# A change to a kernel

A Trainium2 kernel in Tile. Each change is traced through the code before it is run; then its result is given, and at the end why.

## The inputs

From the reference program:

~~~python
kernel_name = 'mk_conv_seq_d2_conv_nchw128_3ca195'
~~~

The reference program's inputs, by name, type and shape:

~~~text
x: float32 [32, 128, 56, 56]
L0_conv_dw_kernel: float32 [128, 1, 7, 7]
L0_conv_dw_bias: float32 [128]
L0_conv_ln_gamma: float32 [128]
L0_conv_ln_beta: float32 [128]
L0_conv_Wg: float32 [128, 8]
L0_conv_bg: float32 [8]
L0_conv_W1: float32 [8, 128, 512]
L0_conv_b1: float32 [8, 512]
L0_conv_W2: float32 [8, 512, 128]
L0_conv_b2: float32 [8, 128]
L0_conv_layer_scale: float32 [128, 1, 1]
L1_conv_w1: float32 [8, 128]
L1_conv_b1: float32 [8]
L1_conv_g1: float32 [8]
L1_conv_be1: float32 [8]
L1_conv_m1: float32 [8]
L1_conv_v1: float32 [8]
L1_conv_wh: float32 [128, 8]
L1_conv_bh: float32 [128]
L1_conv_ww: float32 [128, 8]
L1_conv_bw: float32 [128]
L1_conv_wc: float32 [128, 128, 3, 3]
L1_conv_bc: float32 [128]
L1_conv_g2: float32 [128]
L1_conv_be2: float32 [128]
L1_conv_m2: float32 [128]
L1_conv_v2: float32 [128]
~~~

## The kernel

This version passes the check below. Parts that the changes do not touch are left out, as marked.

~~~python
from contextlib import ExitStack
import concourse.bass as bass
import concourse.tile as tile
from concourse import mybir
from concourse.masks import make_identity
# ... lines 6 to 11 stand in the diff
PSUM = bass.MemoryType.PSUM
DRAM = bass.MemoryType.DRAM
N, C, H, W = 32, 128, 56, 56
HW = H * W
T = N * HW
E = 8
CAP = int(1.25 * T / E)
FF = 4 * C
P = 128
# ... lines 21 to 30 stand in the diff
@with_exitstack
def moe_conv_then_coordatt_kernel(ctx: ExitStack, tc: tile.TileContext, a: dict, out: bass.AP):
# ... lines 33 to 41 stand in the diff
        (eng or nc.sync).dma_start(t, src)
# ... lines 43 to 56 stand in the diff
    beta_bc = load("beta_bc", [P, C], a["ln_beta"].rearrange("c x -> x c").partition_broadcast(P))
    wg = load("wg", [C, E], a["Wg"])
    bg_bc = load("bg_bc", [P, E], a["bg"].partition_broadcast(P))
    proj = const.tile([C, C + E], F32, name="proj")
    nc.vector.tensor_scalar(proj[:, 0:C], ident, -1.0 / C, None, ALU.add)
    logit_c = const.tile([P, E], F32, name="logit_c")
    with tc.tile_pool(name="setup", bufs=1) as sp, tc.tile_pool(name="setup_ps", bufs=1, space=PSUM) as spp:
        wgg = sp.tile([C, E], F32, name="wgg")
        nc.vector.tensor_scalar(wgg, wg, gamma_c, None, ALU.mult)
        pw = spp.tile([C, E], F32, name="pw")
        nc.tensor.matmul(pw, lhsT=proj[:, 0:C], rhs=wgg, start=True, stop=True)
        nc.vector.tensor_copy(proj[:, C : C + E], pw)
        beta_w = sp.tile([C, P], F32, name="beta_w")
        nc.vector.tensor_copy(beta_w, bc(beta_c, [C, P]))
        pb = spp.tile([P, E], F32, name="pb")
        nc.tensor.matmul(pb, lhsT=beta_w, rhs=wg, start=True, stop=True)
        nc.vector.tensor_tensor(logit_c, pb, bg_bc, ALU.add)
    with ExitStack() as st:
        cp1 = st.enter_context(tc.tile_pool(name="dwc", bufs=1))
        xp = st.enter_context(tc.tile_pool(name="dwx", bufs=3))
        wp = st.enter_context(tc.tile_pool(name="dww", bufs=3))
        yp = st.enter_context(tc.tile_pool(name="dwy", bufs=3))
        pp = st.enter_context(tc.tile_pool(name="dwp", bufs=8, space=PSUM))
        K2 = 2 * H
        half = cp1.tile([K2, 2], F32, name="half")
        nc.gpsimd.memset(half, 1.0)
        nc.gpsimd.affine_select(out=half[:, 0:1], in_=half[:, 0:1], compare_op=ALU.is_gt, fill=0.0,
                                base=H, pattern=[[0, 1]], channel_multiplier=-1)
        nc.gpsimd.affine_select(out=half[:, 1:2], in_=half[:, 1:2], compare_op=ALU.is_ge, fill=0.0,
                                base=-H, pattern=[[0, 1]], channel_multiplier=1)
        dwb = cp1.tile([K2, C // 2], F32, name="dwb")
        for c in range(2):
            nc.sync.dma_start(dwb[c * H : (c + 1) * H, :], a["dw_bias"][c : c + 1, :].partition_broadcast(H))
        taps = a["dw_kernel"]
        NB = 4
        NI = N // NB
        for cp in range(C // 2):
            hk = wp.tile([K2, 7, H], F32, tag="hk", name=f"hk{cp}")
            for c in range(2):
                src = bass.AP(taps.tensor, taps.offset + (2 * cp + c) * 7 * WIN, [[1, H], [WIN, 7], [1, H]])
                nc.sync.dma_start(hk[c * H : (c + 1) * H], src)
            xt = xp.tile([K2, N, W], F32, tag="xt", name=f"xt{cp}")
            nc.sync.dma_start(xt, a["x"][:, 2 * cp : 2 * cp + 2].rearrange("n c h w -> (c h) n w"))
            band = wp.tile([K2, 7, 2, H], F32, tag="band", name=f"band{cp}")
            for c in range(2):
                nc.vector.tensor_scalar(band[:, :, c, :], hk[:, :, ::-1], half[:, c : c + 1], None, ALU.mult)
            yt = yp.tile([K2, N, W], F32, tag="yt", name=f"yt{cp}")
            for b in range(NB):
                acc = pp.tile([K2, NI, W], F32, tag="acc", name=f"acc{cp}_{b}")
                im = slice(b * NI, (b + 1) * NI)
                for n, dw in enumerate((3, 0, 1, 2, 4, 5, 6)):
                    s = dw - 3
                    lo, hi = max(0, -s), W - max(0, s)
                    nc.tensor.matmul(
                        acc[:, :, lo:hi],
                        lhsT=band[:, dw].rearrange("p c h -> p (c h)"),
                        rhs=xt[:, im, lo + s : hi + s],
                        start=(n == 0),
                        stop=(n == 6),
                    )
                if b % 2 == 0:
                    nc.scalar.activation(yt[:, im, :], acc, AF.Identity, bias=dwb[:, cp : cp + 1])
                else:
                    nc.vector.tensor_scalar(yt[:, im, :], acc, dwb[:, cp : cp + 1], None, ALU.add)
# ... lines 121 to 137 stand in the diff
            yf = yt.rearrange("c n f -> c (n f)")
            cen = cp1.tile([P, TPP, C + E], F32, tag="cen", name=f"cen{i}")
            for g in range(0, TPP, 3):
                m = min(3, TPP - g)
                ps = pp.tile([P, 3, C + E], F32, tag="ps", name=f"lnps{i}_{g}")
                for j in range(m):
                    nc.tensor.matmul(ps[:, j, :], lhsT=yf[:, (g + j) * P : (g + j + 1) * P], rhs=proj,
                                     start=True, stop=True)
                if (g // 3) % 2 == 0:
# ... lines 147 to 361 stand in the diff
        kp = st.enter_context(tc.tile_pool(name="ck", bufs=4))
        sp = st.enter_context(tc.tile_pool(name="cs", bufs=2))
        op = st.enter_context(tc.tile_pool(name="co", bufs=2))
        ptp = st.enter_context(tc.tile_pool(name="cpt", bufs=2, space=PSUM))
        psp = st.enter_context(tc.tile_pool(name="cps", bufs=1, space=PSUM))
        pcp = st.enter_context(tc.tile_pool(name="cpc", bufs=3, space=PSUM))
        MIP = 8
        def vec(name, n):
            t = cp1.tile([n, 1], F32, name=f"v_{name}")
            nc.sync.dma_start(t, a[name])
            return t
        wc = cp1.tile([C, 9, C], F32, name="wc")
        nc.sync.dma_start(wc, a["wc"])
        w1t = cp1.tile([C, MIP], F32, name="w1t")
        nc.sync.dma_start(w1t, a["w1"])
        wht = cp1.tile([MIP, C], F32, name="wht")
        nc.sync.dma_start(wht, a["wh"])
        wwt = cp1.tile([MIP, C], F32, name="wwt")
        nc.sync.dma_start(wwt, a["ww"])
        for t in (wht, wwt):
            nc.vector.tensor_scalar(t, t, 1.0 / 6.0, None, ALU.mult)
        bh, bw = vec("bh", C), vec("bw", C)
        def folded(g, be, mean, v, b, n):
            vg, vb, vm, vv, vbias = (vec(x, n) for x in (g, be, mean, v, b))
            s = cp1.tile([n, 1], F32, name=f"s_{g}")
            o = cp1.tile([n, 1], F32, name=f"o_{g}")
            mh = cp1.tile([n, 1], F32, name=f"mh_{g}")
            nc.gpsimd.memset(mh, -0.5)
            nc.vector.tensor_scalar(s, vv, 1e-5, None, ALU.add)
            nc.gpsimd.tensor_tensor(s, s, mh, ALU.pow)
            nc.vector.tensor_tensor(s, s, vg, ALU.mult)
            nc.vector.tensor_tensor(o, vbias, vm, ALU.subtract)
            nc.vector.tensor_tensor(o, o, s, ALU.mult)
            nc.vector.tensor_tensor(o, o, vb, ALU.add)
            return s, o
        s1, o1 = folded("g1", "be1", "m1", "v1", "b1m", MIP)
        s2, o2 = folded("g2", "be2", "m2", "v2", "bc", C)
        pads = []
        for k in range(4):
            t = cp1.tile([C, H + 2, W + 2], F32, name=f"pad{k}")
            nc.gpsimd.memset(t, 0.0)
            pads.append(t)
        QT = 7
        L = H + W
        def load_pair(i):
            x1 = xp.tile([C, 2, HW], F32, tag="x1", name=f"x1_{i}")
            nc.sync.dma_start(x1, a["x"][2 * i : 2 * i + 2].rearrange("n c h w -> c n (h w)"))
            return x1
# ... lines 410 to 426 stand in the diff
                pt = ptp.tile([C, 4 * P], F32, tag="pt", name=f"cpt{i}_{q}_{g}")
                for j in range(n):
                    nc.tensor.transpose(pt[:, j * P : (j + 1) * P], xn[:, g + j, :], ident)
                cols = slice((q * QT + g) * P, (q * QT + g + n) * P)
                nc.vector.tensor_tensor(xf[:, cols], pt[:, 0 : n * P], xf[:, cols], ALU.add)
        def attend(i, im, x1):
            img = x1[:, im, :].rearrange("c (h w) -> c h w", h=H)
            nm = f"{i}_{im}"
            qs = sp.tile([C, L, 4], F32, tag="qs", name=f"qs{nm}")
            nc.vector.tensor_reduce(qs[:, 0:H, :], img.rearrange("c h (q v) -> c h q v", q=4), AX.X, ALU.add)
            nc.vector.tensor_reduce(qs[:, H:L, :], img.rearrange("c (q v) w -> c w q v", q=4), AX.X, ALU.add)
            ab = sp.tile([C, L], F32, tag="ab", name=f"ab{nm}")
            sm = sp.tile([C, L], F32, tag="sm", name=f"sm{nm}")
            nc.vector.tensor_tensor(ab, qs[:, :, 0], qs[:, :, 1], ALU.add)
            nc.vector.tensor_tensor(sm, qs[:, :, 2], qs[:, :, 3], ALU.add)
            nc.vector.tensor_tensor(sm, sm, ab, ALU.add)
            nc.vector.tensor_scalar(sm, sm, 1.0 / 56, None, ALU.mult)
            nc.vector.scalar_tensor_tensor(sm, ab, 1.0 / 28, sm, ALU.mult, ALU.add)
            nc.vector.scalar_tensor_tensor(sm, qs[:, :, 0], 1.0 / 14, sm, ALU.mult, ALU.add)
            py = psp.tile([MIP, L], F32, tag="py", name=f"cpy{nm}")
            nc.tensor.matmul(py, lhsT=w1t, rhs=sm, start=True, stop=True)
            z = sp.tile([MIP, L], F32, tag="z", name=f"z{nm}")
            r = sp.tile([MIP, L], F32, tag="r", name=f"r{nm}")
            nc.vector.tensor_scalar(z, py, s1, o1, ALU.mult, ALU.add)
            nc.vector.tensor_scalar(r, z, 3.0, 0.0, ALU.add, ALU.max)
            nc.vector.scalar_tensor_tensor(z, r, 6.0, z, ALU.min, ALU.mult)
            ah = sp.tile([C, H], F32, tag="ah", name=f"ah{nm}")
            aw = sp.tile([C, W], F32, tag="aw", name=f"aw{nm}")
            ph = psp.tile([C, H], F32, tag="ph", name=f"cph{nm}")
            pw = psp.tile([C, W], F32, tag="pw", name=f"cpw{nm}")
            nc.tensor.matmul(ph, lhsT=wht, rhs=z[:, 0:H], start=True, stop=True)
            nc.tensor.matmul(pw, lhsT=wwt, rhs=z[:, H:L], start=True, stop=True)
            nc.scalar.activation(ah, ph, AF.Sigmoid, bias=bh)
            nc.scalar.activation(aw, pw, AF.Sigmoid, bias=bw)
            pad = pads[(2 * i + im) % 4]
            inner = pad[:, 1 : H + 1, 1 : W + 1]
            nc.vector.tensor_tensor(img, img, bc(aw.unsqueeze(1), [C, H, W]), ALU.mult)
            nc.vector.tensor_tensor(inner, img, bc(ah.unsqueeze(2), [C, H, W]), ALU.mult)
        RC = 8
        def conv(i, im, chunks, ot):
            pad = pads[(2 * i + im) % 4]
            for ch in chunks:
                pc = pcp.tile([C, RC, W], F32, tag="pc", name=f"pc{i}_{im}_{ch}")
                for t in range(9):
                    dh, dw = divmod(t, 3)
                    nc.tensor.matmul(pc, lhsT=wc[:, t, :], rhs=pad[:, ch * RC + dh : ch * RC + dh + RC, dw : dw + W],
                                     start=(t == 0), stop=(t == 8))
                nc.scalar.activation(ot[:, ch * RC : (ch + 1) * RC, :], pc, AF.Silu, bias=o2, scale=s2)
        NCH = H // RC
        NQ = TPP // QT
        last = None
        for i in range(NPAIR + 1):
            x1 = load_pair(i) if i < NPAIR else None
            todo = []
            if last is not None:
                for im in range(2):
                    ot = op.tile([C, H, W], F32, tag="ot", name=f"ot{last}_{im}")
                    todo += [(last, im, ch, ot) for ch in range(NCH)]
            def some(n):
                for pi, im, ch, ot in todo[:n]:
                    conv(pi, im, [ch], ot)
                    if ch == NCH - 1:
                        nc.scalar.dma_start(out[2 * pi + im], ot)
                del todo[:n]
            for q in range(NQ):
                if x1 is not None:
                    combine(i, q, x1)
                    if q == (NQ - 1) // 2:
                        attend(i, 0, x1)
                    if q == NQ - 1:
                        attend(i, 1, x1)
                some(2)
            last = i
def _layout(np, v):
    k = np.zeros((C, 7, WIN), np.float32)
    k[:, :, H - 4 : H + 3] = v["L0_conv_dw_kernel"][:, 0].transpose(0, 2, 1)
    col = lambda x: x.reshape(-1, 1)
    return {
        "x": v["x"],
        "dw_kernel": k,
        "dw_bias": v["L0_conv_dw_bias"].reshape(C // 2, 2).T,
# ... lines 508 to 512 left out
        "b1": v["L0_conv_b1"].reshape(E, FF // P, P).transpose(2, 0, 1),
        "W2": v["L0_conv_W2"],
        "b2": v["L0_conv_b2"],
        "layer_scale": v["L0_conv_layer_scale"].reshape(1, C),
        "w1": v["L1_conv_w1"].T,
# ... lines 518 to 522 left out
        "wh": v["L1_conv_wh"].T,
        "bh": col(v["L1_conv_bh"]),
        "ww": v["L1_conv_ww"].T,
        "bw": col(v["L1_conv_bw"]),
        "wc": v["L1_conv_wc"].transpose(1, 2, 3, 0).reshape(C, 9, C),
        "bc": col(v["L1_conv_bc"]),
# ... lines 529 to 533 left out
def kernel(**inputs):
# ... lines 535 to 541 left out
    for name, v in _layout(_np, {k: _np.asarray(x) for k, x in inputs.items()}).items():
        v = _np.ascontiguousarray(v)
        arrays[f"in_{name}"] = v
        args[name] = nc.dram_tensor(f"in_{name}", v.shape, _mybir.dt.from_np(v.dtype), kind="ExternalInput").ap()
# ... lines 546 to 550 left out
~~~

## The check

Each version is built for the chip and then run in the instruction-level simulator with its race detector on. The run must end, and the outputs must be finite and agree with the reference within bounds. A version can fail by a data race, a semaphore race, a deadlock, NaN or inf, wrong values, a read of memory that it has not written, or a refusal by the build. The simulator fills memory that was never written with NaN and refuses most reads of bytes that still belong to an earlier tile. Tile gives a tile its slot at its first write; tiles of one tag take their slots in the order in which the code first writes them, while other ready work may be reordered; a deadlock over slots is found when the kernel is built. The race detector takes semaphore waits and drains, with what follows from them, as order. Queue order serves between TensorE's matmuls and transposes, except in the row-tile case below; on another engine it does not order a compute instruction's write after an earlier compute instruction's read, whatever the distance. It also counts as data races, when nothing orders them, two engines on one PSUM bank and 32-partition quadrant, reads included; two matmuls from different row tiles of one tiling mode into one bank and quadrant; and two Pool instructions in which different Q7 cores both read or both write the same 16 partitions, the cores being counted from each operand's start partition. A wait on an engine's compute instruction covers its earlier compute instructions. Most reads of SBUF or PSUM bytes last written under another tensor's name are refused, padding included.

## Change 1, to the kernel above

~~~diff
--- before.py
+++ after.py
@@ -6,6 +6,8 @@
 from concourse._compat import with_exitstack
 F32 = mybir.dt.float32
 I32 = mybir.dt.int32
+U16 = mybir.dt.uint16
+F16 = mybir.dt.float16
 AF = mybir.ActivationFunctionType
 ALU = mybir.AluOpType
 AX = mybir.AxisListType
@@ -21,10 +23,10 @@
 NT = T // P
 NPAIR = N // 2
 TPP = 2 * HW // P
-EC = E * CAP
-GP = 112
-GB = CAP // GP
+ST = -(-CAP // P)
 BLK = 4
+RW = C + E
+KB = 8
 WIN = 2 * H - 1
 def bc(ap, shape):
     return ap.to_broadcast(shape)
@@ -33,9 +35,8 @@
     nc = tc.nc
     dram = ctx.enter_context(tc.tile_pool(name="dram", bufs=1, space=DRAM))
     y_d = dram.tile([N, C, HW], F32, name="y_d")
-    xn_d = dram.tile([T, C], F32, name="xn_d")
-    yf_d = dram.tile([EC + 1, C], F32, name="yf_d")
-    ids_d = dram.tile([EC + 2 * T, 1], I32, name="ids_d")
+    xn_d = dram.tile([T + P, RW], F32, name="xn_d")
+    acc_d = dram.tile([T + P, C], F32, name="acc_d")
     const = ctx.enter_context(tc.tile_pool(name="const", bufs=1))
     def load(name, shape, src, eng=None):
         t = const.tile(list(shape), F32, name=name)
@@ -43,14 +44,10 @@
         return t
     ident = const.tile([P, P], F32, name="ident")
     make_identity(nc, ident)
-    g1_all = const.tile([P, NT], F32, name="g1_all")
-    g2_all = const.tile([P, NT], F32, name="g2_all")
-    gi1 = const.tile([P, NT], I32, name="gi1")
-    gi2 = const.tile([P, NT], I32, name="gi2")
-    zeros = const.tile([P, EC // P], I32, name="zeros")
-    nc.gpsimd.memset(zeros, 0)
-    nc.scalar.dma_start(ids_d[0:EC].rearrange("(p n) x -> p (n x)", p=P), zeros)
-    nc.scalar.dma_start(yf_d[EC : EC + 1, :], zeros[0:1, 0:C].bitcast(F32))
+    zeros = const.tile([P, RW], F32, name="zeros")
+    nc.gpsimd.memset(zeros, 0.0)
+    nc.scalar.dma_start(xn_d[T : T + P, :], zeros)
+    nc.scalar.dma_start(acc_d[T : T + P, :], zeros[:, 0:C])
     gamma_c = load("gamma_c", [C, 1], a["ln_gamma"])
     beta_c = load("beta_c", [C, 1], a["ln_beta"])
     gamma_bc = load("gamma_bc", [P, C], a["ln_gamma"].rearrange("c x -> x c").partition_broadcast(P))
@@ -121,17 +118,53 @@
             nc.scalar.dma_start(
                 y_d[:, 2 * cp : 2 * cp + 2, :].rearrange("n c (h w) -> (c h) n w", h=H), yt
             )
-    lg_stack = ExitStack()
-    lgp = lg_stack.enter_context(tc.tile_pool(name="lgp", bufs=1))
-    lg = lgp.tile([P, E, NT], F32, name="lg")
+    pr_stack = ExitStack()
+    prp = pr_stack.enter_context(tc.tile_pool(name="prp", bufs=1))
+    prio = prp.tile([P, E, NT], F32, name="prio")
     with ExitStack() as st:
         yp = st.enter_context(tc.tile_pool(name="lny", bufs=2))
         cp1 = st.enter_context(tc.tile_pool(name="lnc", bufs=2))
         xp = st.enter_context(tc.tile_pool(name="lnx", bufs=2))
-        sp = st.enter_context(tc.tile_pool(name="lns", bufs=3))
+        sp = st.enter_context(tc.tile_pool(name="lns", bufs=2))
         pp = st.enter_context(tc.tile_pool(name="lnp", bufs=8, space=PSUM))
         mhalf = sp.tile([P, TPP], F32, name="mhalf", bufs=1)
         nc.gpsimd.memset(mhalf, -0.5)
+        rank_e = sp.tile([P, E], F32, name="rank_e", bufs=1)
+        for e in range(E):
+            nc.gpsimd.memset(rank_e[:, e : e + 1], float(E - e))
+        by_e = [P, TPP, E]
+        def over_tokens(x):
+            return bc(x.unsqueeze(1), by_e)
+        def over_experts(x):
+            return bc(x.unsqueeze(2), by_e)
+        def gates(i, l, xn):
+            small = lambda n: sp.tile([P, TPP], F32, tag=n, name=f"{n}{i}")
+            t = sp.tile(by_e, F32, tag="gt", name=f"gt{i}")
+            oh = [sp.tile(by_e, F32, tag=f"oh{k}", name=f"oh{k}_{i}") for k in range(2)]
+            m = [small(f"m{k}") for k in range(2)]
+            mx, w0, w1 = small("mx"), small("w0"), small("w1")
+            for k in range(2):
+                nc.vector.tensor_reduce(m[k], l, AX.X, ALU.max)
+                nc.vector.tensor_tensor(t, l, over_experts(m[k]), ALU.is_equal)
+                nc.gpsimd.tensor_tensor(t, t, over_tokens(rank_e), ALU.mult)
+                nc.vector.tensor_reduce(mx, t, AX.X, ALU.max)
+                nc.vector.tensor_tensor(oh[k], over_tokens(rank_e), over_experts(mx), ALU.is_equal)
+                if k == 0:
+                    nc.vector.scalar_tensor_tensor(l, oh[0], -3.0e38, l, ALU.mult, ALU.add)
+            nc.vector.tensor_tensor(mx, m[1], m[0], ALU.subtract)
+            nc.scalar.activation(mx, mx, AF.Exp)
+            nc.vector.tensor_scalar(mx, mx, 1.0, None, ALU.min)
+            nc.vector.tensor_scalar(m[0], mx, 1.0, None, ALU.add)
+            nc.vector.reciprocal(w0, m[0])
+            nc.vector.tensor_scalar(w0, w0, 0.5, 1.0, ALU.max, ALU.min)
+            nc.vector.tensor_tensor(w1, mx, w0, ALU.mult)
+            nc.gpsimd.tensor_tensor(t, oh[0], oh[1], ALU.add)
+            nc.vector.tensor_tensor(
+                prio[:, :, i * TPP : (i + 1) * TPP].rearrange("p e t -> p t e"), t, over_experts(w0), ALU.mult
+            )
+            nc.vector.tensor_tensor(t, oh[0], over_experts(w0), ALU.mult)
+            nc.gpsimd.tensor_tensor(oh[1], oh[1], over_experts(w1), ALU.mult)
+            nc.vector.tensor_tensor(xn[:, :, C : C + E], t, oh[1], ALU.add)
         for i in range(NPAIR):
             yt = yp.tile([C, 2, HW], F32, tag="yt", name=f"lnyt{i}")
             nc.sync.dma_start(yt, y_d[2 * i : 2 * i + 2].rearrange("n c f -> c n f"))
@@ -147,215 +180,271 @@
                     nc.scalar.copy(cen[:, g : g + m, :], ps[:, 0:m, :])
                 else:
                     nc.vector.tensor_copy(cen[:, g : g + m, :], ps[:, 0:m, :])
-            xn = xp.tile([P, TPP, C], F32, tag="xn", name=f"xn{i}")
+            row = xp.tile([P, TPP, RW], F32, tag="xn", name=f"xn{i}")
+            xn = row[:, :, 0:C]
             nc.scalar.activation(xn, cen[:, :, 0:C], AF.Square)
             var = sp.tile([P, TPP], F32, tag="var", name=f"var{i}")
             nc.vector.tensor_reduce(var, xn, AX.X, ALU.add)
             nc.vector.tensor_scalar(var, var, 1.0 / C, 1e-6, ALU.mult, ALU.add)
             rstd = sp.tile([P, TPP], F32, tag="rstd", name=f"rstd{i}")
             nc.gpsimd.tensor_tensor(rstd, var, mhalf, ALU.pow)
-            lgs = sp.tile([P, TPP, E], F32, tag="lgs", name=f"lgs{i}")
-            nc.vector.tensor_tensor(lgs, cen[:, :, C : C + E], bc(rstd.unsqueeze(2), [P, TPP, E]), ALU.mult)
-            nc.vector.tensor_tensor(
-                lg[:, :, i * TPP : (i + 1) * TPP].rearrange("p e t -> p t e"),
-                lgs, bc(logit_c.unsqueeze(1), [P, TPP, E]), ALU.add,
-            )
             nc.vector.tensor_tensor(xn, cen[:, :, 0:C], bc(rstd.unsqueeze(2), [P, TPP, C]), ALU.mult)
             nc.vector.tensor_tensor(xn, xn, bc(gamma_bc.unsqueeze(1), [P, TPP, C]), ALU.mult)
             nc.gpsimd.tensor_tensor(xn, xn, bc(beta_bc.unsqueeze(1), [P, TPP, C]), ALU.add)
-            nc.scalar.dma_start(
-                xn_d[i * TPP * P : (i + 1) * TPP * P, :].rearrange("(j p) c -> p j c", p=P), xn
-            )
+            lgs = sp.tile(by_e, F32, tag="lgs", name=f"lgs{i}")
+            nc.vector.tensor_tensor(lgs, cen[:, :, C : C + E], over_experts(rstd), ALU.mult)
+            nc.vector.tensor_tensor(lgs, lgs, over_tokens(logit_c), ALU.add)
+            gates(i, lgs, row)
+            rows = slice(i * TPP * P, (i + 1) * TPP * P)
+            nc.scalar.dma_start(acc_d[rows, :].rearrange("(j p) c -> p j c", p=P), xn)
+            nc.scalar.dma_start(xn_d[rows, :].rearrange("(j p) c -> p j c", p=P), row)
     with ExitStack() as st:
+        rc = st.enter_context(tc.tile_pool(name="rc", bufs=1))
         rp = st.enter_context(tc.tile_pool(name="rt", bufs=1))
         sp = st.enter_context(tc.tile_pool(name="rts", bufs=2))
-        pp = st.enter_context(tc.tile_pool(name="rtp", bufs=2, space=PSUM))
-        full = [P, E, NT]
-        t1 = rp.tile(full, F32, name="t1")
-        t2 = rp.tile(full, F32, name="t2")
-        oh = [rp.tile(full, F32, name=f"oh{k}") for k in range(2)]
-        m = [rp.tile([P, NT], F32, name=f"m{k}") for k in range(2)]
-        w = [rp.tile([P, NT], F32, name=f"w{k}") for k in range(2)]
-        mx = rp.tile([P, NT], F32, name="mx")
-        by_token = "p e t -> p t e"
-        def over_tokens(x):
-            return bc(x.unsqueeze(2), full)
-        def over_experts(x):
-            return bc(x.unsqueeze(1), full)
-        rank_e = rp.tile([P, E], F32, name="rank_e")
-        ones = rp.tile([P, P], F32, name="ones")
+        rpp = st.enter_context(tc.tile_pool(name="rtp", bufs=2, space=PSUM))
+        ones = rc.tile([P, P], F32, name="ones")
         nc.gpsimd.memset(ones, 1.0)
-        before = rp.tile([P, P], F32, name="before")
+        ones_h = rc.tile([P, P], F16, name="ones_h")
+        nc.gpsimd.memset(ones_h, 1.0)
+        ones_t = rc.tile([P, NT], F16, name="ones_t")
+        nc.gpsimd.memset(ones_t, 1.0)
+        before = rc.tile([P, P], F32, name="before")
         nc.gpsimd.affine_select(out=before, in_=ones, compare_op=ALU.is_gt, fill=0.0,
                                 base=0, pattern=[[1, P]], channel_multiplier=-1)
-        col_e = rp.tile([P, E, E], F32, name="col_e")
-        nc.gpsimd.memset(col_e, 0.0)
-        for e in range(E):
-            nc.gpsimd.memset(rank_e[:, e : e + 1], float(E - e))
-            nc.gpsimd.memset(col_e[:, e, e : e + 1], 1.0)
-        row_e = rp.tile([E, E, P], F32, name="row_e")
-        nc.gpsimd.memset(row_e, 1.0)
-        nc.gpsimd.affine_select(out=row_e, in_=row_e, compare_op=ALU.is_equal, fill=0.0,
-                                base=0, pattern=[[-1, E], [0, P]], channel_multiplier=1)
-        for k in range(2):
-            nc.vector.tensor_reduce(m[k], lg.rearrange(by_token), AX.X, ALU.max)
-            nc.vector.tensor_tensor(t1, lg, over_experts(m[k]), ALU.is_equal)
-            nc.vector.tensor_tensor(t1, t1, over_tokens(rank_e), ALU.mult)
-            nc.vector.tensor_reduce(mx, t1.rearrange(by_token), AX.X, ALU.max)
-            nc.vector.tensor_tensor(oh[k], over_tokens(rank_e), over_experts(mx), ALU.is_equal)
-            if k == 0:
-                nc.vector.scalar_tensor_tensor(lg, oh[0], -3.0e38, lg, ALU.mult, ALU.add)
-        nc.vector.tensor_tensor(mx, m[1], m[0], ALU.subtract)
-        nc.scalar.activation(mx, mx, AF.Exp)
-        nc.vector.tensor_scalar(mx, mx, 1.0, None, ALU.min)
-        nc.vector.tensor_scalar(m[0], mx, 1.0, None, ALU.add)
-        nc.vector.reciprocal(w[0], m[0])
-        nc.vector.tensor_scalar(w[0], w[0], 0.5, 1.0, ALU.max, ALU.min)
-        nc.vector.tensor_tensor(w[1], mx, w[0], ALU.mult)
-        nc.vector.tensor_tensor(t2, oh[0], oh[1], ALU.add)
-        nc.vector.tensor_tensor(lg, t2, over_experts(w[0]), ALU.mult)
-        thr = rp.tile([P, E], F32, name="thr")
+        before_h = rc.tile([P, P], F16, name="before_h")
+        nc.vector.tensor_copy(before_h, before)
+        behind_h = rc.tile([P, P], F16, name="behind_h")
+        nc.vector.tensor_scalar(behind_h, before, -1.0, None, ALU.add)
+        ii = rc.tile([P, ST], I32, name="ii")
+        iota_h = rc.tile([P, ST], F32, name="iota_h")
+        nc.gpsimd.iota(ii, pattern=[[1, ST]], base=0, channel_multiplier=0)
+        nc.vector.tensor_copy(iota_h, ii)
+        kk = rc.tile([P, KB], I32, name="kk")
+        iota_k = rc.tile([P, KB], F32, name="iota_k")
+        nc.gpsimd.iota(kk, pattern=[[1, KB]], base=0, channel_multiplier=0)
+        nc.vector.tensor_copy(iota_k, kk)
+        pk = rc.tile([P, KB], F32, name="pk")
+        nc.gpsimd.iota(kk, pattern=[[P, KB]], base=0, channel_multiplier=1)
+        nc.vector.tensor_copy(pk, kk)
+        pcol = pk[:, 0:1]
+        spare = rc.tile([P, 1], F32, name="spare")
+        nc.vector.tensor_scalar(spare, pcol, float(T), None, ALU.add)
+        shift = rc.tile([P, 1], F32, name="shift")
+        nc.vector.tensor_scalar(shift, pcol, float(P), -float(P * P), ALU.mult, ALU.add)
+        nc.vector.tensor_tensor(shift, shift, spare, ALU.subtract)
+        thr = rc.tile([P, E], F32, name="thr")
         nc.vector.memset(thr, 0.5)
-        def counts(op, scalars, dst, name):
+        junk = rp.tile([P, NT], F32, name="junk")
+        def counts(op, scalars, name):
             cnt = sp.tile([P, E], F32, tag="cnt", name=f"cnt_{name}")
             for e in range(E):
-                nc.vector.tensor_scalar(dst[:, e, :], lg[:, e, :], scalars[:, e : e + 1], None, op, ALU.add,
+                nc.vector.tensor_scalar(junk, prio[:, e, :], scalars[:, e : e + 1], None, op, ALU.add,
                                         accum_out=cnt[:, e : e + 1])
-            tot = pp.tile([P, E], F32, tag="tot", name=f"tot_{name}")
+            tot = rpp.tile([P, E], F32, tag="r", name=f"tot_{name}")
             nc.tensor.matmul(tot, lhsT=ones, rhs=cnt, start=True, stop=True)
             return tot
         for b in range(1, 25):
             mid = sp.tile([P, E], F32, tag="mid", name=f"mid{b}")
             nc.vector.tensor_scalar(mid, thr, 2.0**-b, None, ALU.add)
-            tot = counts(ALU.is_ge, mid, t1, str(b))
+            tot = counts(ALU.is_ge, mid, str(b))
             enough = sp.tile([P, E], F32, tag="enough", name=f"enough{b}")
             nc.vector.tensor_scalar(enough, tot, float(CAP), 2.0**-b, ALU.is_ge, ALU.mult)
             nc.vector.tensor_tensor(thr, thr, enough, ALU.add)
-        tot = counts(ALU.is_gt, thr, t1, "gt")
-        room = rp.tile([P, E], F32, name="room")
+        tot = counts(ALU.is_gt, thr, "gt")
+        room = rc.tile([P, E], F32, name="room")
         nc.vector.tensor_scalar(room, tot, -1.0, float(CAP), ALU.mult, ALU.add)
-        for e in range(E):
-            nc.vector.tensor_scalar(lg[:, e, :], lg[:, e, :], thr[:, e : e + 1], None, ALU.is_equal)
         HT = NT // 2
-        def prefix(src, name, use):
-            run = sp.tile([E, NT], F32, tag="run", bufs=1, name=f"run_{name}")
-            sums = sp.tile([E, NT], F32, tag="sums", bufs=1, name=f"sums_{name}")
-            one = sp.tile([E, NT], F32, tag="one", bufs=1, name=f"one_{name}")
-            nc.gpsimd.memset(one, 1.0)
+        def route(e, idx):
+            nm = f"_{e}"
+            tl = lambda n, shape, dt: rp.tile(list(shape), dt, tag=n, name=n + nm)
+            eq = tl("eq", [P, NT], F16)
+            nc.vector.tensor_scalar(eq, prio[:, e, :], thr[:, e : e + 1], None, ALU.is_equal)
+            run = tl("run", [P, NT], F16)
+            nc.vector.tensor_tensor_scan(run, ones_t, eq, 0.0, ALU.mult, ALU.add)
+            yield
+            keep = tl("keep", [P, NT], F16)
             for h in range(2):
                 cols = slice(h * HT, (h + 1) * HT)
-                ps = pp.tile([E, HT], F32, tag="sum", name=f"ps_{name}{h}")
-                for e in range(E):
-                    nc.tensor.matmul(ps, lhsT=col_e[:, e, :], rhs=src[:, e, cols],
-                                     start=(e == 0), stop=(e == E - 1))
-                nc.vector.tensor_copy(sums[:, cols], ps)
-            nc.vector.tensor_tensor_scan(run, one, sums, 0.0, ALU.mult, ALU.add)
-            nc.vector.tensor_tensor(run, run, sums, ALU.subtract)
-            for e in range(E):
-                for h in range(2):
-                    cols = slice(h * HT, (h + 1) * HT)
-                    ps = pp.tile([P, HT], F32, tag="pre", name=f"pre_{name}{e}{h}")
-                    nc.tensor.matmul(ps, lhsT=before, rhs=src[:, e, cols], start=True, stop=False)
-                    nc.tensor.matmul(ps, lhsT=row_e[:, e, :], rhs=run[:, cols], start=False, stop=True)
-                    use(e, cols, ps)
-        prefix(lg, "eq", lambda e, cols, ps: nc.vector.scalar_tensor_tensor(
-            t2[:, e, cols], ps, room[:, e : e + 1], lg[:, e, cols], ALU.is_lt, ALU.mult))
-        nc.vector.tensor_tensor(t1, t1, t2, ALU.add)
-        prefix(t1, "slot", lambda e, cols, ps: nc.vector.scalar_tensor_tensor(
-            lg[:, e, cols], ps, float(e * CAP), t1[:, e, cols], ALU.add, ALU.mult))
-        tok = rp.tile([P, NT], I32, name="tok")
-        nc.gpsimd.iota(tok, pattern=[[P, NT]], base=0, channel_multiplier=1)
-        tok_f = rp.tile([P, NT], F32, name="tok_f")
-        nc.vector.tensor_copy(tok_f, tok)
-        for k, (gate, gidx) in enumerate(((g1_all, gi1), (g2_all, gi2))):
-            slot = sp.tile([P, NT], F32, tag="slot", bufs=1, name=f"slot{k}")
-            kept = sp.tile([P, NT], F32, tag="kept", bufs=1, name=f"kept{k}")
-            lost = sp.tile([P, NT], F32, tag="lost", bufs=1, name=f"lost{k}")
-            sidx = rp.tile([P, NT], I32, name=f"sidx{k}")
-            nc.vector.tensor_tensor(t2, oh[k], lg, ALU.mult)
-            nc.vector.tensor_reduce(slot, t2.rearrange(by_token), AX.X, ALU.add)
-            nc.vector.tensor_tensor(t2, oh[k], t1, ALU.mult)
-            nc.vector.tensor_reduce(kept, t2.rearrange(by_token), AX.X, ALU.add)
-            nc.vector.tensor_tensor(gate, w[k], kept, ALU.mult)
-            nc.vector.tensor_scalar(lost, kept, -1.0, 1.0, ALU.mult, ALU.add)
-            nc.vector.scalar_tensor_tensor(gidx, lost, float(EC), slot, ALU.mult, ALU.add)
-            nc.vector.tensor_scalar(kept, tok_f, float(EC + k * T), None, ALU.add)
-            nc.vector.tensor_tensor(kept, kept, lost, ALU.mult)
-            nc.vector.tensor_tensor(sidx, kept, slot, ALU.add)
-            for t in range(NT):
-                d = nc.gpsimd.indirect_dma_start(
-                    out=ids_d[:, :],
-                    out_offset=bass.IndirectOffsetOnAxis(ap=sidx[:, t : t + 1], axis=0),
-                    in_=tok[:, t : t + 1],
-                    in_offset=None,
-                )
-                tc.declare_no_dep(d.ins, group="ids", reason="no two tokens have a row in common")
-                tc.add_to_no_dep_group("ids", d.ins)
-    lg_stack.close()
-    with ExitStack() as st:
+                ps = rpp.tile([P, HT], F32, tag="r", name=f"pre{nm}{h}")
+                nc.tensor.matmul(ps, lhsT=ones_h, rhs=run[:, cols], start=True, stop=False)
+                nc.tensor.matmul(ps, lhsT=behind_h, rhs=eq[:, cols], start=False, stop=True)
+                nc.vector.scalar_tensor_tensor(keep[:, cols], ps, room[:, e : e + 1], eq[:, cols],
+                                               ALU.is_lt, ALU.mult)
+            yield
+            nc.vector.scalar_tensor_tensor(keep, prio[:, e, :], thr[:, e : e + 1], keep, ALU.is_gt, ALU.add)
+            yield
+            gone = tl("gone", [P, NT], F16)
+            nc.vector.tensor_tensor_scan(gone, ones_t, keep, 0.0, ALU.add, ALU.subtract)
+            n = tl("n", [P, 1], F16)
+            nc.vector.tensor_scalar(n, gone[:, NT - 1 : NT], -1.0, float(NT), ALU.mult, ALU.add)
+            base = rpp.tile([P, 1], F32, tag="r", name=f"base{nm}")
+            nc.tensor.matmul(base, lhsT=before_h, rhs=n, start=True, stop=True)
+            yield
+            bi = tl("bi", [P, 1], I32)
+            nc.vector.tensor_copy(bi, base)
+            lo = tl("lo", [P, 1], I32)
+            nc.vector.tensor_scalar(lo, bi, P - 1, None, ALU.bitwise_and)
+            nc.vector.tensor_scalar(bi, bi, 7, None, ALU.logical_shift_right)
+            room_l = tl("room_l", [P, 1], F32)
+            nc.vector.tensor_scalar(room_l, lo, -1.0, float(P), ALU.mult, ALU.add)
+            h0 = tl("h0", [P, 1], F32)
+            nc.vector.tensor_copy(h0, bi)
+            yield
+            v = tl("v", [P, KB * P], U16)
+            nc.vector.memset(v[:, 0:P], 0)
+            nc.vector.memset(v[:, P + NT : KB * P], 0)
+            nc.vector.scalar_tensor_tensor(v[:, P : P + NT], gone, room_l, keep, ALU.add, ALU.mult)
+            yield
+            bit = tl("bit", [P, P + NT], U16)
+            W_ = P + NT
+            for b in range(10):
+                s = 1 << b
+                nc.vector.tensor_scalar(bit, v[:, 0:W_], b, 1, ALU.logical_shift_right, ALU.bitwise_and)
+                nc.vector.tensor_tensor(bit, bit, v[:, 0:W_], ALU.mult)
+                nc.vector.tensor_tensor(v[:, 0:W_], v[:, 0:W_], bit, ALU.subtract)
+                nc.vector.tensor_tensor(v[:, 0 : W_ - s], v[:, 0 : W_ - s], bit[:, s:W_], ALU.add)
+                yield
+            dist = tl("dist", [P, KB * P], F16)
+            nc.vector.tensor_copy(dist, v)
+            full = tl("full", [P, KB * P], F16)
+            nc.vector.tensor_scalar(full, v, 0, None, ALU.is_gt)
+            yield
+            hk = tl("hk", [P, KB], F32)
+            nc.vector.tensor_scalar(hk, iota_k, h0, None, ALU.add)
+            hot = tl("hot", [P, 2, KB, ST], F16)
+            nc.vector.tensor_tensor(hot[:, 0], bc(iota_h.unsqueeze(1), [P, KB, ST]),
+                                    bc(hk.unsqueeze(2), [P, KB, ST]), ALU.is_equal)
+            nc.vector.tensor_tensor(hot[:, 1], hot[:, 0], bc(pk.unsqueeze(2), [P, KB, ST]), ALU.mult)
+            yield
+            ps = rpp.tile([P, 2, ST], F32, tag="r", name=f"ids{nm}")
+            for g, src in enumerate((dist, full)):
+                for k in range(KB):
+                    nc.tensor.matmul(ps[:, g, :], lhsT=src[:, k * P : (k + 1) * P], rhs=hot[:, g, k, :],
+                                     start=(k == 0), stop=(k == KB - 1))
+            yield
+            q = tl("q", [P, ST], F32)
+            qi = tl("qi", [P, ST], I32)
+            a = tl("a", [P, ST], F32)
+            nc.vector.tensor_copy(q, ps[:, 1, :])
+            nc.vector.tensor_copy(qi, ps[:, 1, :])
+            nc.vector.tensor_scalar(qi, qi, P - 1, None, ALU.bitwise_and)
+            nc.vector.tensor_tensor(q, ps[:, 0, :], q, ALU.add)
+            yield
+            nc.vector.tensor_scalar(a, qi, -float(P - 1), shift, ALU.mult, ALU.add)
+            nc.vector.scalar_tensor_tensor(a, q, float(P), a, ALU.mult, ALU.add)
+            nc.vector.scalar_tensor_tensor(a, ps[:, 0, :], 0.0, a, ALU.is_gt, ALU.mult)
+            nc.vector.tensor_scalar(idx, a, spare, None, ALU.add)
+            yield
         cp1 = st.enter_context(tc.tile_pool(name="fc", bufs=1))
         wp = st.enter_context(tc.tile_pool(name="fw", bufs=2))
-        xp = st.enter_context(tc.tile_pool(name="fx", bufs=4))
-        hp = st.enter_context(tc.tile_pool(name="fh", bufs=3))
-        op = st.enter_context(tc.tile_pool(name="fo", bufs=3))
-        ptp = st.enter_context(tc.tile_pool(name="fpt", bufs=2, space=PSUM))
-        php = st.enter_context(tc.tile_pool(name="fph", bufs=4, space=PSUM))
+        xp = st.enter_context(tc.tile_pool(name="fx", bufs=5))
+        tp = st.enter_context(tc.tile_pool(name="ft", bufs=2))
+        hp = st.enter_context(tc.tile_pool(name="fh", bufs=2))
+        op = st.enter_context(tc.tile_pool(name="fo", bufs=4))
+        ptp = st.enter_context(tc.tile_pool(name="fpt", bufs=1, space=PSUM))
+        php = st.enter_context(tc.tile_pool(name="fph", bufs=3, space=PSUM))
         pyp = st.enter_context(tc.tile_pool(name="fpy", bufs=2, space=PSUM))
         NF = FF // P
         ls_bc = cp1.tile([P, C], F32, name="ls_bc")
         nc.sync.dma_start(ls_bc, a["layer_scale"].partition_broadcast(P))
         b1 = cp1.tile([P, E, NF], F32, name="b1")
         nc.sync.dma_start(b1, a["b1"])
-        b2 = cp1.tile([GP, E, C], F32, name="b2")
-        nc.sync.dma_start(b2, a["b2"].rearrange("e c -> (e c)").unsqueeze(0).partition_broadcast(GP)
+        b2 = cp1.tile([P, E, C], F32, name="b2")
+        nc.sync.dma_start(b2, a["b2"].rearrange("e c -> (e c)").unsqueeze(0).partition_broadcast(P)
                           .rearrange("p x (e c) -> p (x e) c", e=E))
-        nc.vector.tensor_tensor(b2, b2, bc(ls_bc[0:GP].unsqueeze(1), [GP, E, C]), ALU.mult)
-        def front(e, i, w1, idx):
-            xg = xp.tile([GP, BLK, C], F32, tag="xg", name=f"xg{e}_{i}")
-            for k in range(BLK):
-                j = i * BLK + k
+        nc.vector.tensor_tensor(b2, b2, bc(ls_bc.unsqueeze(1), [P, E, C]), ALU.mult)
+        tiles = [(t, min(P, CAP - t * P)) for t in range(ST)]
+        blocks = [tiles[i : i + BLK] for i in range(0, ST, BLK)]
+        def gather(e, i, idx):
+            xg = xp.tile([P, BLK, RW], F32, tag="xg", name=f"xg{e}_{i}")
+            for k, (t, n) in enumerate(blocks[i]):
                 nc.gpsimd.indirect_dma_start(
-                    out=xg[:, k, :], out_offset=None, in_=xn_d[:, :],
-                    in_offset=bass.IndirectOffsetOnAxis(ap=idx[:, j : j + 1], axis=0),
+                    out=xg[0:n, k, :], out_offset=None, in_=xn_d[:, :],
+                    in_offset=bass.IndirectOffsetOnAxis(ap=idx[0:n, t : t + 1], axis=0),
                 )
-            pt = ptp.tile([C, BLK, GP], F32, tag="pt", name=f"pt{e}_{i}")
-            for k in range(BLK):
-                nc.tensor.transpose(pt[:, k, :], xg[:, k, :], ident[0:GP, 0:GP])
-            xt = xp.tile([C, BLK * GP], F32, tag="xt", name=f"fxt{e}_{i}")
-            nc.vector.tensor_copy(xt, pt.rearrange("c k s -> c (k s)"))
-            ht = hp.tile([P, NF, BLK * GP], F32, tag="ht", name=f"ht{e}_{i}")
+            return xg
+        def front(e, i, w1, xg):
+            N_ = sum(n for _, n in blocks[i])
+            pt = ptp.tile([C, BLK * P], F32, tag="pt", name=f"pt{e}_{i}")
+            for k, (t, n) in enumerate(blocks[i]):
+                nc.tensor.transpose(pt[:, k * P : k * P + n], xg[0:n, k, 0:C], ident[0:n, 0:n])
+            xt = tp.tile([C, BLK * P], F32, tag="xt", name=f"fxt{e}_{i}")
+            nc.vector.tensor_copy(xt[:, 0:N_], pt[:, 0:N_])
+            ht = hp.tile([P, NF, BLK * P], F32, tag="ht", name=f"ht{e}_{i}")
             for f in range(NF):
-                ph = php.tile([P, BLK * GP], F32, tag="ph", name=f"ph{e}_{i}_{f}")
-                nc.tensor.matmul(ph, lhsT=w1[:, f * P : (f + 1) * P], rhs=xt, start=True, stop=True)
-                nc.scalar.activation(ht[:, f, :], ph, AF.Gelu, bias=b1[:, e, f : f + 1])
+                ph = php.tile([P, BLK * P], F32, tag="ph", name=f"ph{e}_{i}_{f}")
+                nc.tensor.matmul(ph[:, 0:N_], lhsT=w1[:, f * P : (f + 1) * P], rhs=xt[:, 0:N_], start=True, stop=True)
+                nc.scalar.activation(ht[:, f, 0:N_], ph[:, 0:N_], AF.Gelu, bias=b1[:, e, f : f + 1])
             return ht
-        def back(e, i, w2, ht):
-            py = pyp.tile([GP, BLK, C], F32, tag="py", name=f"py{e}_{i}")
-            for k in range(BLK):
+        def back(e, i, w2, ht, xg):
+            py = pyp.tile([P, BLK, C], F32, tag="py", name=f"py{e}_{i}")
+            for k, (t, n) in enumerate(blocks[i]):
                 for f in range(NF):
-                    nc.tensor.matmul(py[:, k, :], lhsT=ht[:, f, k * GP : (k + 1) * GP], rhs=w2[:, f, :],
+                    nc.tensor.matmul(py[0:n, k, :], lhsT=ht[:, f, k * P : k * P + n], rhs=w2[:, f, :],
                                      start=(f == 0), stop=(f == NF - 1))
-            yo = op.tile([GP, BLK, C], F32, tag="yo", name=f"yo{e}_{i}")
-            nc.vector.tensor_tensor(yo, py, bc(b2[:, e : e + 1, :], [GP, BLK, C]), ALU.add)
-            nc.sync.dma_start(
-                yf_d[e * CAP : (e + 1) * CAP, :].rearrange("(p b) c -> p b c", p=GP)[:, i * BLK : (i + 1) * BLK, :],
-                yo,
-            )
-        pending = None
-        for e in range(E):
+            yo = op.tile([P, BLK, C], F32, tag="yo", name=f"yo{e}_{i}")
+            whole = [x for x in blocks[i] if x[1] == P]
+            parts = [(0, len(whole), P)] if whole else []
+            parts += [(k, k + 1, n) for k, (t, n) in enumerate(blocks[i]) if n < P]
+            for k0, k1, n in parts:
+                shape = [n, k1 - k0, C]
+                nc.vector.tensor_tensor(yo[0:n, k0:k1, :], py[0:n, k0:k1, :], bc(b2[0:n, e : e + 1, :], shape), ALU.add)
+                nc.vector.tensor_tensor(yo[0:n, k0:k1, :], yo[0:n, k0:k1, :],
+                                        bc(xg[0:n, k0:k1, C + e : C + e + 1], shape), ALU.mult)
+            return yo
+        def scatter(e, i, yo, idx):
+            for k, (t, n) in enumerate(blocks[i]):
+                d = nc.gpsimd.indirect_dma_start(
+                    out=acc_d[:, :], out_offset=bass.IndirectOffsetOnAxis(ap=idx[0:n, t : t + 1], axis=0),
+                    in_=yo[0:n, k, :], in_offset=None, compute_op=ALU.add,
+                )
+                tc.declare_no_dep(d.ins, group=f"acc{e}", reason="an expert has a token once")
+                tc.add_to_no_dep_group(f"acc{e}", d.ins)
+        def new_idx(e):
+            return rp.tile([P, ST], I32, tag="idx", bufs=2, name=f"idx{e}")
+        def weights(e):
             w1 = wp.tile([C, FF], F32, tag="w1", name=f"w1_{e}")
             nc.sync.dma_start(w1, a["W1"][e])
             w2 = wp.tile([P, NF, C], F32, tag="w2", name=f"w2_{e}")
             nc.sync.dma_start(w2, a["W2"][e].rearrange("(f p) c -> p f c", p=P))
-            nc.vector.tensor_tensor(w2, w2, bc(ls_bc.unsqueeze(1), [P, NF, C]), ALU.mult)
-            idx = wp.tile([GP, GB], I32, tag="idx", name=f"idx{e}")
-            nc.sync.dma_start(idx, ids_d[e * CAP : (e + 1) * CAP].rearrange("(p b) x -> p (b x)", p=GP))
-            for i in range(GB // BLK):
-                ht = front(e, i, w1, idx)
-                if pending is not None:
-                    back(*pending)
-                pending = (e, i, w2, ht)
-        back(*pending)
+            nc.gpsimd.tensor_tensor(w2, w2, bc(ls_bc.unsqueeze(1), [P, NF, C]), ALU.mult)
+            return w1, w2
+        NB_ = len(blocks)
+        idx = new_idx(0)
+        for _ in route(0, idx):
+            pass
+        idxs, ws = {0: idx}, {0: weights(0)}
+        routing = iter(())
+        order = [(e, i) for e in range(E) for i in range(NB_)]
+        xgs, hts, yos = {}, {}, {}
+        AHEAD = 2
+        for s in range(len(order) + 2):
+            if s == 0:
+                for x in order[:AHEAD]:
+                    xgs[x] = gather(*x, idxs[x[0]])
+            if s < len(order):
+                e, i = order[s]
+                if i == 0 and e + 1 < E:
+                    idxs[e + 1] = new_idx(e + 1)
+                    routing = route(e + 1, idxs[e + 1])
+                if i == NB_ // 2 and e + 1 < E:
+                    ws[e + 1] = weights(e + 1)
+                if i >= NB_ - AHEAD - 1:
+                    for _ in routing:
+                        pass
+                if s + AHEAD < len(order):
+                    x = order[s + AHEAD]
+                    xgs[x] = gather(*x, idxs[x[0]])
+                hts[e, i] = front(e, i, ws[e][0], xgs[e, i])
+                next(routing, None)
+            if 0 < s <= len(order):
+                x = order[s - 1]
+                yos[x] = back(*x, ws[x[0]][1], hts.pop(x), xgs.pop(x))
+            if s > 1:
+                x = order[s - 2]
+                scatter(*x, yos.pop(x), idxs[x[0]])
+    pr_stack.close()
     with ExitStack() as st:
         cp1 = st.enter_context(tc.tile_pool(name="cc", bufs=1))
         xp = st.enter_context(tc.tile_pool(name="cx", bufs=2))
@@ -410,17 +499,7 @@
         def combine(i, q, x1):
             j0 = i * TPP + q * QT
             xn = kp.tile([P, QT, C], F32, tag="cxn", name=f"cxn{i}_{q}")
-            nc.sync.dma_start(xn, xn_d[j0 * P : (j0 + QT) * P, :].rearrange("(j p) c -> p j c", p=P))
-            for k, (gate, gidx) in enumerate(((g1_all, gi1), (g2_all, gi2))):
-                yk = kp.tile([P, QT, C], F32, tag=f"cy{k}", name=f"cy{k}_{i}_{q}")
-                for j in range(QT):
-                    nc.gpsimd.indirect_dma_start(
-                        out=yk[:, j, :], out_offset=None, in_=yf_d[:, :],
-                        in_offset=bass.IndirectOffsetOnAxis(ap=gidx[:, j0 + j : j0 + j + 1], axis=0),
-                    )
-                for j in range(QT):
-                    nc.vector.scalar_tensor_tensor(xn[:, j, :], yk[:, j, :], gate[:, j0 + j : j0 + j + 1],
-                                                   xn[:, j, :], ALU.mult, ALU.add)
+            nc.sync.dma_start(xn, acc_d[j0 * P : (j0 + QT) * P, :].rearrange("(j p) c -> p j c", p=P))
             xf = x1.rearrange("c n f -> c (n f)")
             for g in range(0, QT, 4):
                 n = min(4, QT - g)
~~~

### Trace

1. Hunks in order.
- New dtypes `U16`, `F16`; constants `ST`, `RW`, `KB`.
- DRAM: `xn_d` becomes [T+P, 136], `acc_d` is new, and the spare rows of both are zeroed.
- `prio` replaces `lg`; `gates` moves into the LN loop; `row` is stored to `xn_d`, `xn` to `acc_d`.
- Routing becomes the generator `route` (fp16 scans, uint16 compaction, fp16 matmuls; PSUM tag `r`, bufs 2).
- FFN: pools resized, `gather`, `scatter` with `compute_op=ALU.add`, a pipelined loop.
- `combine` reads `acc_d` only.

2. Numbers. T = 100352, CAP = 15680, NT = 784, TPP = 49, ST = 123 (122 full tiles, last n = 64), 31 blocks, RW = 136, HT = 392, W_ = 912, KB·P = 1024.

3. PSUM banks. `rtp` 2, `fpt` 1, `fph` 3, `fpy` 2 make 8. Tag `r` is largest at 392·4 = 1568 B; `ids` is 984 B; `pt`, `ph`, `py` are 2048 B each. All fit. In `ids`, group g=0 ends with k=7 before g=1 issues `start`; the Trainium skill, "PSUM — Partial Sum Buffer", states that a first matmul clears bits and not data, so `ps[:, 0, :]` survives. The same holds for `py`.

4. SBUF. LN stage: `prio` 25088, `yt` 50176, `cen` 53312, `row` 53312, four `by_e` tags 12544, small tags about 3 KB, `const` about 3 KB: about 200.5 KB, against about 213 KB usable. FFN stage: `prio` 25 KB, route tiles about 23 KB, weights 8 KB, `xg` 11 KB, `ht` 16 KB, `yo` 8 KB, the rest under 20 KB. Space is ample.

5. First reads. `row[:, :, C:C+E]` is written by the last line of `gates` before the `xn_d` store. `keep` halves are written before `keep` is read. `v` is covered by two memsets and `v[:, P : P + NT]`. For the last block N_ = 320, and `pt`, `xt`, `ht` are read only in 0:320; `xg[0:64, 2]`, `py[0:64, 2]`, `yo[0:64, 2]` match their writes through `parts` = (0,2,128), (2,3,64). `junk` is write-only.

6. Tie order. `ones_h`·`run` at column t counts ties in columns ≤ t over all partitions. `behind_h[q,p]` = `before` − 1 is −1 for q ≥ p, which removes ties of column t at partitions ≥ p. The result is the count of earlier ties in token order t·P+p. Values ≤ 784 are exact in fp16; the sum is fp32. Kept count = gt + min(room, ties) ≤ CAP. With fewer than CAP routed tokens `thr` stays 0.5, and unrouted tokens have `prio` 0, so they match neither test.

7. Compaction. `gone[t]` = (t+1) − kept so far; `n` = NT − `gone[NT-1]`; `base` is the exclusive prefix over partitions. The r-th kept element at column t sits at P+t with value (t − r) + (P − lo) ≥ 1, so it lands at lo + r. Maximum distance 783+128 = 911 < 1024: ten bits. Could elements collide? Distances never decrease along the row. For i < j, positions after the low bits differ by (pj − pi) − (dj mod s − di mod s); the bracket is at most dj − di, which is below pj − pi. No collision. For b = 9 the slice is `v[:, 0:400]` against `bit[:, 512:912]`, legal. `bit` = 0/1 times `v` stays ≤ 911.

8. Slot decode. Slot = h0·128 + position, so tile h = h0+k and row j = position mod 128. `hot[:,1]` holds p + 128k ≤ 1023, exact in fp16. One source owns each slot. q = d + p + 128k; `qi` = p. Then a = 128(d+p+128k) − 127p + 128j − 128² − spare. Since d + 128k + j − 128 = t, a = 128t + p − spare; adding `spare` gives the token. Empty slots have `ps[:,0,:]` = 0 and get T+j, a zeroed row with gate 0. Columns with h0+k ≥ 123 match nothing and hold no element, as slots are < CAP. Kept slots < 15680 lie within n = 64 of tile 122.

9. Operand legality. Bitwise operations use equal integer dtypes in and out (`lo`, `bi`, `bit`, `qi`). `q = ps[:,0,:] + q` has one PSUM input. GpSimd touches only SBUF. The accumulate DMA is on `nc.gpsimd`, as required. Does the builder refuse a scan with an fp16 output (`run`, `gone`) as low-precision accumulation? The passing code scanned in fp32; the Trainium skill does not say, and the printed lines cannot settle it.

10. Slots over the loop. `route` has 9 yields before the bit loop's 10 and about 5 after; `next` runs once per step, and i ≥ 28 drains the rest before `gather` of (e+1, 0) at i = 29. `idx` bufs 2: `idx{e+1}` is written near i ≈ 21 of expert e, after the last scatter of e−1 at i = 1. `w1`/`w2` for e+1 at i = 15 replace e−1, last read at i = 0. `xg`: at step s tiles s−1..s+2 live, 4 of 5. `ht` 2 of 2, `yo` at most 2 of 4. Tag `r`: each tile is read within the same `route`. No cycle. `a` inside `route` is local and does not shadow `a["W1"]`.

11. Scatter ordering. `tc.declare_no_dep(d.ins, group=f"acc{e}")` removes Tile's dependencies among the scatters of one expert; across experts Tile keeps the dependency on `acc_d`, and `combine` waits on it. Are rows unique within an expert? Real tokens are. Empty slots all use `spare` = T+j. Within one DMA j differs, so indices are unique. If an expert keeps fewer than CAP tokens by enough to leave the same j empty in two tiles, two unordered accumulating DMAs both read and write row T+j. The Trainium skill, "DMA: Bandwidth & Descriptors", warns that an accumulating DMA beside another access of the same bytes needs a wait.

12. Does that occur? Top-2 gives 2T = 200704 assignments, mean 25088 per expert, against CAP 15680. An expert is under-full only below 62% of the mean. With LN-normalised inputs and random `Wg`, shares vary with column norms and bias only mildly, so full experts are the likely case; then every slot used (tile 122 only to row 63) is a real token and no spare row is scattered. The input generator is left out, so this stays a data-dependent possibility. `thr` on a 2^-24 grid over [0.5, 1] hits a `prio` value exactly, so ties fill `room` and the count is exactly CAP.

13. Arithmetic. acc = xn + Σ gate·(py + b2·ls) with `w2` scaled by `ls_bc`, as the removed `combine` computed. The gate column C+e holds w0 or w1 for the chosen expert.

14. Weighing. No fault is certain. Possible ones: a builder refusal of the fp16 scans or integer operand mixes (met first), then a race on spare rows if an expert is under-full. The riskiest access is the grouped scatter-add into `acc_d`, closed by unique `idx` from step 8 with full experts. The forecast is a pass.

Verdict before the run: it passes the check (chance of passing: 57 in 100).

### Result

The version failed with a data race.

~~~text
RaceCondition: Single-core race (core 0)
READ(acc_d_59) without proper synchronization with prior op WRITE(acc_d_59) that updates DMASW4_49 to 768, but this READ only waited on DMASW4_49 >= 752. Both are SDMA packets (numbered per (queue, engine) ring, over the whole run, in the order their producers registered them): prior is packet #380 on SWDGE queue 0 (qPoolDynamic) engine 15; current is packet #381 on SWDGE queue 0 (qPoolDynamic) engine 15: same ring (engine 15), but no packet from #380 up to (not including) #381 carries DMB, and a bit on the later packet itself orders nothing before it. Remedy: DMB on the earlier packet (or one [cut]
Prior Instruction I-9104 :  PL DMACopy wait:S[DMASW4_49]>=752 out=[dt.float32@acc_d_59_set:[[128, 100480], [1, 128]]] in=[dt.float32@yo1_14_9024_set+256:[[512, 128], [1, 128]], dt.int32@idx1_5840_set+58:[[123, 128], [1, 1]], R[Pool_last_index_9102]] queue=qPoolDynamic mode=Copy oob_is_err=True cce_op=AluOpType.add single_packet=False ant_dge_precooked=False  update:S[DMASW4_49]+=16
Current Instruction I-9107 :  PL DMACopy wait:S[DMASW5_49]>=752 out=[dt.float32@acc_d_59_set:[[128, 100480], [1, 128]]] in=[dt.float32@yo1_14_9024_set+384:[[512, 128], [1, 128]], dt.int32@idx1_5840_set+59:[[123, 128], [1, 1]], R[Pool_last_index_9105]] queue=qPoolDynamic mode=Copy oob_is_err=True cce_op=AluOpType.add single_packet=False ant_dge_precooked=False  update:S[DMASW5_49]+=16
~~~

## Trying a fix

Step 11 found it. I-9104 and I-9107 scatter-add tiles 58 and 59 of `idx1` within group `acc1`; packet #381's read of `acc_d` can meet #380's write. Empty slots of both tiles name row T+j. Distinct spare rows per slot make the group's declaration true.

~~~diff
--- before.py
+++ after.py
@@ -36,6 +36,6 @@
     dram = ctx.enter_context(tc.tile_pool(name="dram", bufs=1, space=DRAM))
     y_d = dram.tile([N, C, HW], F32, name="y_d")
-    xn_d = dram.tile([T + P, RW], F32, name="xn_d")
-    acc_d = dram.tile([T + P, C], F32, name="acc_d")
+    xn_d = dram.tile([T + ST * P, RW], F32, name="xn_d")
+    acc_d = dram.tile([T + ST * P, C], F32, name="acc_d")
     const = ctx.enter_context(tc.tile_pool(name="const", bufs=1))
     def load(name, shape, src, eng=None):
@@ -47,6 +47,7 @@
     zeros = const.tile([P, RW], F32, name="zeros")
     nc.gpsimd.memset(zeros, 0.0)
-    nc.scalar.dma_start(xn_d[T : T + P, :], zeros)
-    nc.scalar.dma_start(acc_d[T : T + P, :], zeros[:, 0:C])
+    for t in range(ST):
+        nc.scalar.dma_start(xn_d[T + t * P : T + (t + 1) * P, :], zeros)
+        nc.scalar.dma_start(acc_d[T + t * P : T + (t + 1) * P, :], zeros[:, 0:C])
     gamma_c = load("gamma_c", [C, 1], a["ln_gamma"])
     beta_c = load("beta_c", [C, 1], a["ln_beta"])
@@ -229,9 +230,9 @@
         nc.vector.tensor_copy(pk, kk)
         pcol = pk[:, 0:1]
-        spare = rc.tile([P, 1], F32, name="spare")
-        nc.vector.tensor_scalar(spare, pcol, float(T), None, ALU.add)
+        spare = rc.tile([P, ST], F32, name="spare")
+        nc.vector.tensor_scalar(spare, iota_h, float(P), pcol, ALU.mult, ALU.add)
+        nc.vector.tensor_scalar(spare, spare, float(T), None, ALU.add)
         shift = rc.tile([P, 1], F32, name="shift")
         nc.vector.tensor_scalar(shift, pcol, float(P), -float(P * P), ALU.mult, ALU.add)
-        nc.vector.tensor_tensor(shift, shift, spare, ALU.subtract)
         thr = rc.tile([P, E], F32, name="thr")
         nc.vector.memset(thr, 0.5)
@@ -334,6 +335,7 @@
             nc.vector.tensor_scalar(a, qi, -float(P - 1), shift, ALU.mult, ALU.add)
             nc.vector.scalar_tensor_tensor(a, q, float(P), a, ALU.mult, ALU.add)
+            nc.vector.tensor_tensor(a, a, spare, ALU.subtract)
             nc.vector.scalar_tensor_tensor(a, ps[:, 0, :], 0.0, a, ALU.is_gt, ALU.mult)
-            nc.vector.tensor_scalar(idx, a, spare, None, ALU.add)
+            nc.vector.tensor_tensor(idx, a, spare, ALU.add)
             yield
         cp1 = st.enter_context(tc.tile_pool(name="fc", bufs=1))
~~~

An empty slot in tile t, row j now names T + 128t + j, so no two scatters of one expert share a row; across experts the dependency remains. The largest index, 116095, is exact in fp32, and all 15744 spare rows are zeroed in both tensors. `spare` grows by 488 bytes per partition. The remaining risk is a fault the race hid: a wrong value in the under-full routing, or a later race. Those weigh less than the closed collision. Chance of passing: 84 in 100.

The patched version passed the check.

The pass bears out that padding slots sharing spare rows caused the race, and that the fp32 index arithmetic holds for this input; the patched version was not run on a chip. The patch cures the fault: every slot of an expert now has a row of its own, and the waiver keeps its overlap. It gives up DRAM space and zeroes the spare rows with 246 DMAs where 2 stood. The code shows no other scatter to mend.

## Why change 1 failed

The rule that decides the case is from the Trainium skill, "DMA: Bandwidth & Descriptors": an accumulating DMA beside another access of the same bytes must wait for the earlier DMA's semaphore, even on one ring. `declare_no_dep` drops that wait, and no printed line puts another order in its place between I-9104 and I-9107, so here these two DMAs are safe only if they write distinct rows.

Before the change nothing accumulated in DRAM. Each block stored its own slots of `yf_d`, and the scatter into `ids_d` gave every dropped token a row of its own, `EC + k * T` plus the token.

If only spare rows overlap, the outputs are unharmed: their gate is 0, the addend is zero, and `combine` reads rows below T (chip not run).

The trace in hindsight. Step 11 described this race exactly. Step 12 dismissed it with "full experts are the likely case", assuming balanced routing although it admitted that the input generator is left out. Step 14 then called the scatter "closed by unique `idx` from step 8 with full experts", yet no line closes it: step 8 itself gives empty slots T+j.

The printed code provides for under-full experts: `spare`, the zeroed rows `T : T + P`, and the removed zero fill of `ids_d[0:EC]`. The reason string "an expert has a token once" covers tokens, not padding slots. An ordering waiver that holds only for favourable data should have been ranked as the leading fault.

Step 10 miscounted: `route` has 6 yields before the bit loop, not 9; with 10 and 5 the total is 21, so `idx` is written at i = 20 and the slot conclusion stands. Step 9's refusal of fp16 scans did not occur; the patched version keeps them.

To carry over. When `declare_no_dep` groups indirect accumulating DMAs, check that destination rows differ across all DMAs of the group, padding and empty slots included. If uniqueness holds only for a favourable input, treat the race as open.
